# A change to a kernel

A Trainium2 kernel in raw Bass. Each change is traced through the code before it is run; then its result is given, and at the end why.

## The inputs

The reference program's inputs, by name, type and shape:

~~~text
x: float32 [16, 128, 256]
ctx_1024: float32 [16, 128, 256]
L0_attn_rkv_w: float32 [1536, 256]
L0_attn_out_w: float32 [256, 512]
L0_attn_time_decay: float32 [256]
L0_attn_time_first: float32 [256]
L0_attn_time_decay_rev: float32 [256]
L0_attn_time_first_rev: float32 [256]
L0_xattn_Wq: float32 [256, 256]
L0_xattn_bq: float32 [256]
L0_xattn_Wk: float32 [256, 256]
L0_xattn_bk: float32 [256]
L0_xattn_Wv: float32 [256, 256]
L0_xattn_bv: float32 [256]
L0_xattn_Wo: float32 [256, 256]
L0_xattn_bo: float32 [256]
L0_ffn_w_q: float32 [1024, 256]
L0_ffn_w_k: float32 [256, 256]
L0_ffn_w_v: float32 [256, 256]
L0_ffn_w_o: float32 [256, 1024]
L0_ffn_g1: float32 [256]
L0_ffn_g2: float32 [256]
L0_ffn_w_gate: float32 [8, 256]
L0_ffn_w1: float32 [8, 896, 256]
L0_ffn_w3: float32 [8, 896, 256]
L0_ffn_w2: float32 [8, 256, 896]
~~~

## The kernel

This version passes the check below. Parts that the changes do not touch are left out, as marked.

~~~python
from contextlib import ExitStack
import numpy as np
import concourse.bass as bass
from concourse import mybir
F32 = mybir.dt.float32
I32 = mybir.dt.int32
BF16 = mybir.dt.bfloat16
ALU = mybir.AluOpType
ACT = mybir.ActivationFunctionType
AX = mybir.AxisListType
P = 128
B, S, D = 16, 128, 256
TOK = B * S
DC = D // P
GROUPS, GB = 4, 4
# ... lines 16 to 22 left out
E, FFN = 8, 896
FC = FFN // P
LEVELS = 15.0
TILES = 14
NUMBERS = 3 + E
WHOLES = 2 * E
ROWS = P
BLOCKS = (2 * TOK + E * (ROWS - 1)) // ROWS
# ... lines 31 to 35 left out
EPS = 1e-5
C_ID, C_COS, C_SIN, C_MASK, C_BEFORE, C_ONES, C_HEAD = 0, 128, 256, 384, 512, 640, 768
C_IOTA, C_TOKEN, C_LANE = 776, 784, 800
C_PLACE, C_SPARE = 928, 960
C_END = 999
class Steps:
    def __init__(self, eng, sem):
        self.eng, self.sem, self.start, self.base, self.at = eng, sem, 0, 0, 0
    def did(self, ins):
        ins.then_inc(self.sem, 1)
        self.at += 1
    def wait(self):
        self.eng.wait_ge(self.sem, self.base + self.at)
    def turn(self, i, per):
        self.base, self.at = self.start + i * per, 0
    def done(self, turns, per):
        assert self.at == per, f"{self.at} steps a turn, not {per}"
        self.start += turns * per
        self.base, self.at = self.start, 0
# ... lines 55 to 60 left out
class Shared:
    def __init__(self, nc, t, out, top):
        self.nc, self.t, self.out, self.top = nc, t, out, top
        self.steps = {}
        def dram(name, shape, dt=F32):
            return nc.dram_tensor(name, shape, dt, kind="Internal").ap()
        self.numbers_d = dram("numbers_d", (NUMBERS, P, JOB))
        self.levels_d = dram("levels_d", (WHOLES, P, JOB), BF16)
# ... lines 69 to 75 stand in the diff
        self.ident = self.consts[:, C_ID:C_ID + P]
        self.magic = self.buffer(top, "magic", [1])
        self.minus_magic = self.buffer(top, "minus_magic", [1])
        self.minus_half = self.buffer(top, "minus_half", [4])
        self.logits = self.buffer(top, "logits", [B, E])
        self.ident16 = self.buffer(top, "ident16", [P], BF16)
        self.shares = self.buffer(top, "shares", [2, B])
        self.token_of = self.buffer(top, "token_of", [BLOCKS], I32)
# ... lines 84 to 90 left out
        self.row_res = [self.buffer(top, f"row_res{j}", [D]) for j in range(2)]
# ... lines 92 to 104 left out
        self.rows_in = [self.semaphore(f"rows_in{j}") for j in range(2)]
# ... lines 106 to 116 left out
        self.s_consts = self.semaphore("s_consts")
        self.s_fill = self.semaphore("s_fill")
        self.s_held = self.semaphore("s_held")
    def semaphore(self, name):
        return self.top.enter_context(self.nc.semaphore(name))
    def buffer(self, stack, name, shape, dt=F32):
        return stack.enter_context(self.nc.sbuf_tensor(name, [P] + shape, dt))
    def begin(self, sp, stage):
        sp.sem_inc(self.begun, 1)
# ... lines 126 to 136 left out
    def load_cross_weights(self, sp):
# ... lines 138 to 141 left out
        for m in range(2):
            sp.dma_start(self.bias_rows[:, m, :], t["rows"][m:m + 1, :].to_broadcast([P, D])).then_inc(self.cross_loads, 16)
    def load_cross_rows(self, sp, j, n):
        sp.dma_start(self.x_in[j][:, :], self.mixed_d[bass.ds(n * S, S), :]).then_inc(self.rows_in[j], 16)
        sp.dma_start(self.ctx_t[j][:, :, :], self.t["ctx_t"].rearrange("(c p) n -> p c n", p=P)[
            :, :, bass.ds(n * S, S)]).then_inc(self.rows_in[j], 16)
# ... lines 148 to 150 left out
    def load_attend_rows(self, sp, dst, sem, n):
        sp.dma_start(dst[:, :], self.crossed_d[bass.ds(n * S, S), :]).then_inc(sem, 16)
    def load_attend_weights(self, sp):
# ... lines 154 to 158 left out
        for m in range(2):
            sp.dma_start(self.gains[:, m, :], t["rows"][2 + m:3 + m, :].to_broadcast([P, D])).then_inc(self.attend_loads, 16)
MAX, MIN, SCALE, INV, BASE, LOW, HIGH, TMP = range(8)
# ... lines 162 to 167 left out
def group_bias(dve, st, a, spaced):
    def step(ins):
        st.did(ins)
        st.wait()
# ... lines 172 to 174 left out
    st.wait()
# ... lines 176 to 181 left out
def group_steps(dve, st, a, groups):
    def step(ins):
        st.did(ins)
        st.wait()
# ... lines 186 to 190 left out
    step(dve.scalar_tensor_tensor(out=a[:, TMP, :], in0=a[:, MIN, :], scalar=-1.0, in1=a[:, INV, :],
                                  op0=ALU.mult, op1=ALU.mult))
# ... lines 193 to 196 left out
def prep_stage(k):
# ... lines 198 to 212 left out
    TURNS = NUMBERS // 3 - 1
    DVE_TILES = 10
    def in_pipeline(emit, eng, st=None, per=None):
# ... lines 216 to 224 left out
    def sync(sp):
# ... lines 226 to 232 left out
        def element(j, n, more=True, begin=False):
# ... lines 234 to 238 left out
        for j in range(3):
            load(j, j)
            sp.sem_inc(stored[j], 16)
# ... lines 242 to 255 left out
        st = k.steps["dve"]
# ... lines 257 to 273 left out
    def scalar(act):
        def round_levels(j, n):
            act.wait_ge(scale_ready, n + 1)
            for a in range(TILES):
                last = act.activation(level[j][:, a, :], raw[j][:, a, :], ACT.Identity, bias=k.magic[:, :],
                                      scale=stat[j][:, INV, a:a + 1])
            last.then_inc(rounded, 1)
        def take_tiles(j, n, i):
            act.wait_ge(stored[j], 16 * i + 16)
            for b in range(BANKS_JOB):
                tiles = min(4, TILES - 4 * b)
                act.wait_ge(tiles_turned, n * BANKS_JOB + b + 1)
                act.copy(turned[j][:, 4 * b:4 * b + tiles, :],
                         banks[:, 4 * (j % 2) + b, 0:tiles * P].rearrange("p (a b) -> p a b", a=tiles)).then_inc(bank_read, 1)
        def element(j, n, i, more):
            if more > 1:
                round_levels((j + 2) % 3, n + 2)
            take_tiles(j, n, i)
        round_levels(0, 0)
        round_levels(1, 1)
        in_pipeline(element, act)
    def gpsimd(pool):
        def element(j, n, i, more):
            pool.wait_ge(rounded, n + 1)
            pool.sem_inc(k.s_held, 1)
            for a in range(DVE_TILES, TILES):
                last = pool.tensor_scalar(level[j][:, a, :], level[j][:, a, :], stat[j][:, LOW, a:a + 1],
                                          stat[j][:, HIGH, a:a + 1], ALU.max, ALU.min)
            last.then_inc(pool_clipped, 1)
            pool.wait_ge(clipped, n + 1)
            pool.wait_ge(pool_clipped, n + 1)
            pool.sem_inc(k.s_held, 1)
            for a in range(TILES):
                last = pool.tensor_scalar(level[j][:, a, :], level[j][:, a, :], -MAGIC,
                                          stat[j][:, SCALE, a:a + 1], ALU.add, ALU.mult)
            last.then_inc(dequantised, 1)
        pool.sem_inc(dequantised, 3)
        in_pipeline(element, pool)
# ... lines 312 to 325 left out
def mix_stage(k):
# ... lines 327 to 329 left out
    LOADS = 6
    with ExitStack() as own:
        step_decay = k.buffer(own, "step_decay", [UNITS])
        top = [k.buffer(own, f"top{p}", [GB, S + 1]) for p in range(2)]
# ... lines 334 to 363 left out
    def in_groups(emit, eng, st=None, per=None):
# ... lines 365 to 400 left out
        def project(g, u, n, wait=True):
# ... lines 402 to 423 left out
        def step(u, n, g, is_first, is_last):
            if u < 2 or not is_last:
                project(g + (u + 2) // UNITS, (u + 2) % UNITS, n + 2)
            if u == 1 and not is_first:
                copy_rows(g - 1)
                for out in (0, 1):
                    project_out(out, n - 5 + out)
            if u == 2 and not is_first:
                for out in (2, 3):
                    project_out(out, n - 6 + out)
# ... lines 434 to 440 left out
        st = k.steps["act"]
# ... lines 442 to 455 left out
        def step(u, n, g, is_first, is_last):
            if u < 2 or not is_last:
                begin((u + 2) % UNITS, n + 2)
# ... lines 459 to 466 left out
    def gpsimd(pool):
        st = k.steps["pool"]
# ... lines 469 to 487 left out
        def scale(g):
            pool.wait_ge(mix_var, g + 2)
            pool.tensor_tensor(ln_scale[:, :], ln_eps[:, :], k.minus_half[:, 0:GB], ALU.pow).then_inc(mix_scale, 1)
        def step(u, n, g, is_first, is_last):
            if u < 3 or not is_last:
                new_parts((u + 1) % UNITS, n + 1)
            add_old(u, n)
            if u == 2 and not is_first:
                scale(g - 1)
# ... lines 497 to 504 left out
    def vector(dve):
        st = k.steps["dve"]
# ... lines 507 to 555 left out
        def norm_rows(g):
            dve.wait_ge(mix_scale, g + 1)
            dve.wait_ge(mix_stored, 16 * g + 16)
            for b in range(GB):
                last = dve.tensor_scalar(k.mixed[:, b, :], rows_out[:, b, :], ln_mean[:, b, 0:1], ln_scale[:, b:b + 1],
                                         ALU.subtract, ALU.mult)
            last.then_inc(mix_normed, 1)
        def step(u, n, g, is_first, is_last):
            scans(u, n)
            if u < 2 or not is_last:
                gaps((u + 2) % UNITS, n + 2)
            if u == 3 and not is_first:
                norm_rows(g - 1)
            if u and not is_first:
                dve.wait_ge(unit_joined, n - UNITS)
            if u or not is_first:
                finish((u - 1) % UNITS, n - 1)
            if u == 2 and not is_first:
                norm(g - 1)
# ... lines 575 to 601 left out
def cross_stage(k):
# ... lines 603 to 661 left out
    LOADS = 7
    TURNS = B // 2
    TURN, QK, V, SCORES, PROBS_T, HEADS = 0, 1, 2, 3, 5, 7
    joined_read = k.semaphore("joined_read")
    def in_steps(emit, eng, st=None, per=None):
# ... lines 667 to 676 left out
        for j, n, more in ((1, B - 3, 2), (0, B - 2, 1), (1, B - 1, 0)):
# ... lines 678 to 690 left out
        def step(j, n, i, prev, more):
            if more == 2:
                sp.wait_ge(rounded, n + 1)
                k.load_whole(sp, j, n + 2)
                sp.wait_ge(v_ready, n + 1)
                sp.wait_ge(bias_added, n + 1)
                k.load_cross_rows(sp, j, n + 2)
            if more:
                store_steps(1 - j, n + 1)
            if prev:
                store(1 - j, n - 1)
            store_whole(j, n)
# ... lines 703 to 717 left out
    def tensor(pe):
# ... lines 719 to 800 left out
        def step(j, n, i, prev, more):
            def tiles(r):
                turn_whole(j, n, r, min(more, 1))
            scores(j, 1, n)
            if prev:
                turn_heads(1 - j, n - 1, 1)
            turn_probs(0, n)
            if prev:
                join(1 - j, n - 1, 1)
            if more:
                front(1 - j, n + 1, i + 1)
            tiles(0)
            sums(j, 0, n)
            tiles(1)
            turn_probs(1, n)
            if more:
                scores(1 - j, 0, n + 1)
            tiles(2)
            sums(j, 1, n)
            tiles(3)
# ... lines 821 to 825 left out
    def scalar(act):
# ... lines 827 to 833 left out
        def take_qk(j, n):
            act.wait_ge(qk_ready, n + 1)
            for c in range(DC):
                act.activation(k_t[j][:, c, :], banks[:, QK, (DC + c) * P:(DC + c + 1) * P], ACT.Identity,
                               bias=bqk[:, DC + c:DC + c + 1])
            for c in range(DC):
                last = act.activation(q_t[j][:, c, :], banks[:, QK, c * P:(c + 1) * P], ACT.Identity,
                                      bias=bqk[:, c:c + 1])
            last.then_inc(qk_read, 1)
        def soften(h, n):
            act.wait_ge(scores_read, 2 * n + h + 1)
            act.activation(probs[h][:, :, :], probs[h][:, :, :], ACT.Exp, scale=float(XK) ** -0.5).then_inc(exp_ready, 1)
# ... lines 846 to 854 left out
        def round_part(j, n, part):
# ... lines 856 to 859 left out
            for a in ROUND_PARTS[part]:
                last = act.activation(level[j][:, a, :], raw[j][:, a, :], ACT.Identity, bias=stat[j][:, BIAS, a:a + 1],
                                      scale=stat[j][:, INV, a:a + 1])
            if part == 2:
                last.then_inc(rounded, 1)
        def take_whole(j, n, r, i):
# ... lines 866 to 868 left out
            tiles = range(4 * r, min(4 * r + 4, TILES))
            act.copy(whole_t[j][:, tiles.start:tiles.stop, :], banks[:, TURN, 0:len(tiles) * P].rearrange(
                "p (a b) -> p a b", a=len(tiles))).then_inc(whole_read, 1)
        def step(j, n, i, prev, more):
            def tiles(r):
                take_whole(j, n, r, i + 1 - j if prev else 0)
            if prev:
                back(1 - j, n - 1)
            collect(0, n)
            soften(1, n)
            if more:
                take_x(1 - j, n + 1)
            if more:
                round_part(1 - j, n + 1, 0)
                take_qk(1 - j, n + 1)
            tiles(0)
            if more:
                round_part(1 - j, n + 1, 1)
            tiles(1)
            collect(1, n)
            tiles(2)
            if more:
                round_part(1 - j, n + 1, 2)
            tiles(3)
            if more:
                soften(0, n + 1)
# ... lines 895 to 901 left out
    def gpsimd(pool):
        pool.wait_ge(k.begun, k.begins["cross"])
        pool.wait_ge(k.cross_loads, 16 * LOADS)
# ... lines 905 to 915 left out
        def scale(j, n):
            pool.wait_ge(cross_var, n + 1)
            pool.tensor_tensor(ln[j][:, 9:10], ln[j][:, 8:9], k.minus_half[:, 0:1], ALU.pow).then_inc(cross_scale, 1)
        def make_whole(j, n):
            pool.wait_ge(clipped, n + 1)
            pool.sem_inc(k.s_held, 1)
# ... lines 922 to 925 left out
        def step(j, n, i, prev, more):
            make_whole(j, n)
            if prev:
                scale(1 - j, n - 1)
            if more:
                add_bias(1 - j, n + 1, i + 1, not prev)
                spread_keys(1 - j, 0, n + 1)
                spread_keys(1 - j, 1, n + 1)
# ... lines 934 to 938 left out
    def vector(dve):
        st = k.steps["dve"]
# ... lines 941 to 944 left out
        def peaks(h, n):
# ... lines 946 to 948 left out
            st.wait()
            dve.wait_ge(probs_turned, 4 * n + 2 * h + 2)
            dve.tensor_tensor(probs[h][:, :, :], chunk, wide(peak[h][:, :], S), ALU.subtract).then_inc(scores_read, 1)
        def normalise(j, n):
# ... lines 953 to 955 left out
            st.wait()
# ... lines 957 to 964 left out
        def join_norm(j, n, i):
            dve.wait_ge(cross_scale, n + 1)
            dve.wait_ge(k.cross_stored[j], 16 * i + 16)
            dve.tensor_scalar(crossed[j][:, :], joined[j][:, :], ln[j][:, 6:7], ln[j][:, 9:10],
                              ALU.subtract, ALU.mult).then_inc(cross_normed, 1)
# ... lines 970 to 981 left out
        def step(j, n, i, prev, more):
            clip(j, n)
            peaks(1, n)
            if more:
                steps_of(1 - j, n + 1, i + 1 if prev else 0)
            if prev:
                join_stats(1 - j, n - 1)
            if more:
                take_values(1 - j, n + 1)
            if more == 2:
                range_of(j, n + 2, i + 2 - j)
            if more:
                peaks(0, n + 1)
            normalise(j, n)
            if prev:
                join_norm(1 - j, n - 1, i)
        dve.wait_ge(k.begun, k.begins["cross"])
        dve.wait_ge(k.cross_loads, 16 * LOADS)
        dve.sem_inc(joined_read, 1)
        dve.sem_inc(heads_ready, 1)
# ... lines 1002 to 1012 left out
        join_norm(1, B - 1, TURNS - 1)
        st.done(1, st.at)
    return sync, tensor, vector, scalar, gpsimd
def attend_stage(k):
    nc, t, banks = k.nc, k.t, k.banks
    weights, gate_w, gains = k.attend_w, k.gate_w, k.gains
    QKV = (QH + 2 * KVH) * HD
# ... lines 1020 to 1026 stand in the diff
    with ExitStack() as own:
        squares = [k.buffer(own, f"squares{a}", [D]) for a in range(2)]
        rms = [k.buffer(own, f"rms{a}", [3]) for a in range(2)]
        xn = k.buffer(own, "xn", [D])
        xn_t = k.buffer(own, "xn_t", [DC, S])
# ... lines 1032 to 1037 left out
        q_turn = k.buffer(own, "q_turn", [QH, S])
        k_turn = k.buffer(own, "k_turn", [KVH, S])
        probs = k.buffer(own, "att_probs", [QH, S])
# ... lines 1041 to 1046 stand in the diff
        normed = [k.buffer(own, f"normed{j}", [D]) for j in range(2)]
        hn_turn = k.buffer(own, "hn_turn", [DC, S])
        parts = [k.buffer(own, f"normed_parts{j}", [3, D], BF16) for j in range(2)]
        rest = k.buffer(own, "normed_rest", [D])
    names = ("xn_var xn_scale xn_ready xn_turned xn_t_ready kv_ready q_ready roped_q q_rot_ready kv_scaled "
             "kv_rounded k_rot_ready q_turned q_t_ready k_turned k_t_ready scores2 masked peaked exped share_ready probs_ready probs_turned2 "
             "probs_t2 o_summed o_t_ready hidden_ready hn_var hn_scale hn_ready residual_ready hn_turned hn_t_ready logits_ready parts_ready").split()
    s = {n: k.semaphore(n) for n in names}
# ... lines 1055 to 1060 stand in the diff
    HALF_HD = HD // 2
    def in_steps(emit, eng, st=None, per=None):
        for n in range(3):
            emit(n % 2, n, (n - 1) // 2, n, 3)
        if st:
            st.done(1, st.at)
        with eng.Fori(0, TURNS - 3) as i:
# ... lines 1068 to 1073 left out
        for j, n, more in ((1, B - 3, 2), (0, B - 2, 1), (1, B - 1, 0)):
            emit(j, n, (n - 1) // 2, 2, more)
    def sync(sp):
# ... lines 1077 to 1080 left out
        def load_expert(j, n, i):
            sp.dma_start(k.levels[:, bass.ds(n, 1), :].rearrange("p o a -> p (o a)"),
                         k.levels_d[bass.ds(n, 1)].rearrange("o p a -> (o p) a")).then_inc(k.expert_loads, 16)
            sp.dma_start(k.down[:, bass.ds(n, 1), :].rearrange("p o a -> p (o a)"),
                         k.numbers_d[bass.ds(i + 3, 1), :, j * (JOB // 2):(j + 1) * (JOB // 2)].rearrange("o p a -> (o p) a")).then_inc(k.expert_loads, 16)
        def element(j, n, i, rows=True, res=True):
            load_expert(j, n, i)
            sp.wait_ge(s["parts_ready"], n + 3)
# ... lines 1089 to 1094 stand in the diff
                load_row(1 - j, n + 5)
        sp.dma_start(k.level_steps[:, :, :, :].rearrange("p m f c -> p m (f c)"),
# ... lines 1097 to 1102 stand in the diff
            for j in range(2):
                element(j, 2 * i + j, i)
        for n in range(B - 6, B):
            element(n % 2, n, n // 2, n + 5 < B, n + 2 < B)
        for j in range(2):
            sp.wait_ge(attend_stored[j], 16 * TURNS + 16)
    def tensor(pe):
        pe.wait_ge(k.begun, k.begins["attend"])
        pe.wait_ge(k.attend_loads, 16 * LOADS)
# ... lines 1112 to 1179 left out
        def step(j, n, i, prev, more):
            scores(n)
            if prev == 2:
                turn_hn(j, n - 2)
            if more:
                project_kv(n + 1)
            if prev == 2:
                route(n - 2)
            if more:
                project_q(n + 1)
            if more >= 2:
                turn_x(n + 2)
            if prev:
                join(n - 1)
            turn_probs(n)
            if more:
                for m in range(2):
                    turn_q(n + 1, m, more >= 2)
            for m in range(KVH):
                sums(j, n, m)
                if more and m == 0:
                    turn_k(n + 1)
# ... lines 1202 to 1214 left out
    def scalar(act):
        act.wait_ge(k.begun, k.begins["attend"])
        act.wait_ge(k.attend_loads, 16 * LOADS)
# ... lines 1218 to 1220 left out
        def round_kv(n):
            act.wait_ge(s["kv_scaled"], n + 1)
            for a in range(2 * KVH):
                part = banks[:, KV, a * HD:(a + 1) * HD]
                last = act.activation(part, part, ACT.Identity,
                                      bias=kv_stat[:, LOW, a:a + 1], scale=kv_stat[:, INV, a:a + 1])
# ... lines 1227 to 1231 left out
        def take_k(n):
            act.wait_ge(s["k_turned"], n + 1)
            act.copy(k_turn[:, :, :], banks[:, KV, 0:KVH * S].rearrange("p (a s) -> p a s", a=KVH)).then_inc(
# ... lines 1235 to 1253 left out
        def take_logits(n):
            act.wait_ge(s["logits_ready"], n + 1)
            act.copy(k.logits[:, bass.ds(n, 1), :], banks[:, TURN:TURN + 1, D:D + E]).then_inc(k.logits_read, 1)
        def step(j, n, i, prev, more):
            if prev == 2:
                take_hn(n - 2)
                take_logits(n - 2)
            soften(n)
            if more:
                round_kv(n + 1)
            if more >= 2:
                take_x(n + 2)
            take_probs(n)
            if more:
                for m in range(2):
                    take_q(n + 1, m)
            for m in range(KVH):
                take_outputs(n, m)
                if more and m == 0:
                    take_k(n + 1)
        act.sem_inc(k.logits_read, 1)
# ... lines 1275 to 1285 left out
    def gpsimd(pool):
        st = k.steps["pool"]
        pool.wait_ge(k.begun, k.begins["attend"])
        pool.wait_ge(k.attend_loads, 16 * LOADS)
        def rotate(n, m):
            heads = slice(4 * m, 4 * m + 4)
            pool.wait_ge(s["roped_q"], 2 * n + m + 1)
            pool.tensor_tensor(q_rot[:, heads, :], q_rot[:, heads, :], q_sin[:, heads, :],
                               ALU.add).then_inc(s["q_rot_ready"], 1)
# ... lines 1295 to 1304 stand in the diff
            st.did(pool.tensor_copy(parts[j][:, 0, :], normed[j][:, :]))
            st.wait()
            st.did(pool.tensor_tensor(rest[:, :], normed[j][:, :], parts[j][:, 0, :], ALU.subtract))
            st.wait()
            pool.sem_inc(k.s_held, 1)
            st.did(pool.tensor_copy(parts[j][:, 1, :], rest[:, :]))
            st.wait()
            pool.tensor_tensor(parts[j][:, 2, :], rest[:, :], parts[j][:, 1, :], ALU.subtract).then_inc(s["parts_ready"], 1)
        def step(j, n, i, prev, more):
            pool.wait_ge(s["share_ready"], n + 1)
            pool.tensor_tensor(probs[:, :, :], probs[:, :, :], wide(share[:, :], S), ALU.mult).then_inc(s["probs_ready"], 1)
            if more:
                for m in range(2):
                    rotate(n + 1, m)
            if prev:
                scale(1, "hn", n - 1)
# ... lines 1321 to 1327 stand in the diff
        scale(0, "xn", 1)
        for m in range(2):
            rotate(0, m)
# ... lines 1331 to 1337 stand in the diff
        st = k.steps["dve"]
        dve.wait_ge(k.begun, k.begins["attend"])
        dve.wait_ge(k.attend_loads, 16 * LOADS)
        cos, sin = k.consts[:, C_COS:C_COS + HD], k.consts[:, C_SIN:C_SIN + HD]
        mask = k.consts[:, C_MASK:C_MASK + S]
        def mean_square(a, rows, name):
            st.did(dve.tensor_tensor_reduce(squares[a][:, :], rows, rows, 1.0, 0.0, ALU.mult, ALU.add, rms[a][:, 0:1]))
            st.wait()
            dve.tensor_scalar(rms[a][:, 1:2], rms[a][:, 0:1], 1.0 / D, EPS, ALU.mult, ALU.add).then_inc(s[name + "_var"], 1)
# ... lines 1347 to 1367 left out
        def kv_stats(n):
# ... lines 1369 to 1373 left out
            st.wait()
            st.did(dve.tensor_tensor(a[:, TMP, :], a[:, MAX, :], a[:, MIN, :], ALU.subtract))
            st.wait()
            st.did(dve.tensor_scalar(a[:, SCALE, :], a[:, TMP, :], 1e-5, 1.0 / LEVELS, ALU.max, ALU.mult))
            st.wait()
            st.did(dve.reciprocal(a[:, INV, :], a[:, SCALE, :]))
            st.wait()
            st.did(dve.scalar_tensor_tensor(out=a[:, TMP, :], in0=a[:, MIN, :], scalar=-1.0, in1=a[:, INV, :],
                                            op0=ALU.mult, op1=ALU.mult))
            st.wait()
            st.did(dve.tensor_scalar(a[:, BASE, :], a[:, TMP, :], 0.0, LEVELS, ALU.max, ALU.min))
            st.wait()
            dve.tensor_scalar(a[:, LOW, :], a[:, BASE, :], MAGIC, None, ALU.add).then_inc(s["kv_scaled"], 1)
        def kv_scale(j, n):
# ... lines 1388 to 1391 left out
            st.wait()
# ... lines 1393 to 1396 left out
        def rotate_k(j, n):
            keys = kvq[j][:, 0:KVH, :]
            st.wait()
# ... lines 1400 to 1406 left out
            st.wait()
            dve.tensor_tensor(k_rot[:, :, :], k_rot[:, :, :], k_sin[:, :, :], ALU.add).then_inc(s["k_rot_ready"], 1)
        def mask_scores(n):
# ... lines 1410 to 1412 left out
            dve.scalar_tensor_tensor(out=probs[:, :, :], in0=banks[:, Q:Q + 2, :].rearrange("p m (a d) -> p (m a) d", a=4),
                                     scalar=float(HD) ** -0.5, in1=each(mask, QH), op0=ALU.mult, op1=ALU.add).then_inc(s["masked"], 1)
# ... lines 1415 to 1419 left out
        def h_stats(j, n, i):
# ... lines 1421 to 1424 left out
            st.wait()
# ... lines 1426 to 1430 left out
        def step(j, n, i, prev, more):
            mask_scores(n)
            if prev and more >= 2:
                x_norm(j, n + 2)
            if more:
                kv_stats(n + 1)
            shares(n)
            if more:
                for m in range(2):
                    rotate_q(n + 1, m)
                kv_scale(1 - j, n + 1)
                rotate_k(1 - j, n + 1)
            if prev:
                h_stats(1 - j, n - 1, i)
            if more == 3:
                x_stats(1 - j, n + 3, i + 2)
            if prev:
                h_norm(1 - j, n - 1)
# ... lines 1449 to 1465 left out
def route_stage(k):
    nc, t, banks = k.nc, k.t, k.banks
    with ExitStack() as own:
# ... lines 1469 to 1479 left out
        before = k.buffer(own, "before", [E, B])
        per_expert = k.buffer(own, "per_expert", [6, E])
        place = k.buffer(own, "place", [B, E])
        hit = [k.buffer(own, f"hit{m}", [B, E]) for m in range(2)]
        sums = k.buffer(own, "place_sums", [2, B])
        lane = k.buffer(own, "lane", [2, B])
# ... lines 1486 to 1492 stand in the diff
    second_ready = k.semaphore("second_ready")
    second_exped = k.semaphore("second_exped")
    chosen_ready = k.semaphore("chosen_ready")
    counted = k.semaphore("counted")
    blocks_hit = k.semaphore("blocks_hit")
# ... lines 1498 to 1501 left out
    k.tokens_ready = k.semaphore("tokens_ready")
    NEED, BLOCKS_E, UPTO_E, BEGIN, TOTAL, SHIFT = range(6)
    OF_PLACE = banks[:, 1, 0:3 * BLOCKS]
    TOKENS, SHARES, TAKEN = (banks[:, 1, a * BLOCKS:(a + 1) * BLOCKS] for a in range(3))
# ... lines 1506 to 1508 left out
    def tensor(pe):
# ... lines 1510 to 1512 left out
        pe.matmul(ALL, k.consts[:, C_ONES:C_ONES + P], flat, start=True, stop=True).then_inc(counted, 1)
# ... lines 1514 to 1520 left out
    def scalar(act):
        act.wait_ge(second_ready, 1)
        act.activation(second[:, :], peak[:, 1, :], ACT.Exp).then_inc(second_exped, 1)
    def gpsimd(pool):
        for m in range(2):
            pool.wait_ge(blocks_hit, m + 1)
            for times, of in enumerate((k.consts[:, C_PLACE + m * B:C_PLACE + (m + 1) * B], k.shares[:, m, :])):
                last = pool.tensor_tensor(block_hit[:, m, :, times, :], block_hit[:, m, :, 2, :], wide(of, BLOCKS), ALU.mult)
            last.then_inc(numbers_ready, 1)
    def vector(dve):
        st = k.steps["dve"]
        iota = each(k.consts[:, C_IOTA:C_IOTA + E], B)
        def step(ins):
            st.did(ins)
            st.wait()
# ... lines 1536 to 1547 left out
        step(dve.scalar_tensor_tensor(out=other[:, :, :], in0=chosen[0][:, :, :], scalar=LOWEST, in1=less[:, :, :],
                                      op0=ALU.mult, op1=ALU.add))
        choose(1, other[:, :, :])
        dve.tensor_tensor(both[:, :, :], chosen[0][:, :, :], chosen[1][:, :, :], ALU.add).then_inc(chosen_ready, 1)
        dve.sem_inc(second_ready, 1)
# ... lines 1553 to 1568 left out
        step(dve.scalar_tensor_tensor(out=a[:, SHIFT, :], in0=a[:, BEGIN, :], scalar=float(ROWS), in1=before[:, :, 0],
                                      op0=ALU.mult, op1=ALU.subtract))
# ... lines 1571 to 1577 left out
        step(dve.scalar_tensor_tensor(out=lane[:, :, :], in0=block_of[:, :, :], scalar=-float(ROWS), in1=sums[:, :, :],
                                      op0=ALU.mult, op1=ALU.add))
# ... lines 1580 to 1583 left out
        for m in range(2):
            dve.tensor_tensor(row_hit[:, m, :, :], wide(lane[:, m, :], ROWS), each(lanes, B), ALU.is_equal).then_inc(hits_ready, 1)
# ... lines 1586 to 1588 left out
        step(dve.tensor_copy(k.step_pairs[:, :, 0, :], k.level_steps[:, :, :, 0]))
        step(dve.tensor_tensor(passed[:, :, :], wide(blocks, E), each(a[:, UPTO_E, :], BLOCKS), ALU.is_ge))
        step(dve.tensor_reduce(block_sum[:, 0, :], passed[:, :, :], AX.X, ALU.add))
# ... lines 1592 to 1599 stand in the diff
        step(dve.tensor_tensor(target[:, :], target[:, :], TOKENS, ALU.add))
        dve.tensor_copy(k.target_of[:, :], target[:, :]).then_inc(k.tokens_ready, 1)
        st.done(1, st.at)
    return sync, tensor, vector, scalar, gpsimd
def experts_stage(k):
    nc, t, banks = k.nc, k.t, k.banks
    with ExitStack() as own:
        target = [k.buffer(own, f"expert_target{j}", [1], I32) for j in range(2)]
        share = [k.buffer(own, f"expert_share{j}", [1]) for j in range(2)]
        token = [k.buffer(own, f"token{j}", [1], I32) for j in range(2)]
        steps = [k.buffer(own, f"expert_steps{j}", [2, 2, FC]) for j in range(2)]
        rows = [k.buffer(own, f"expert_rows{j}", [3 * DC, P], BF16) for j in range(2)]
# ... lines 1612 to 1617 left out
    rows_in = [k.semaphore(f"expert_rows_in{j}") for j in range(2)]
    steps_ready = k.semaphore("expert_steps_ready")
    target_ready = k.semaphore("target_ready")
    k.scattered = scattered = [k.semaphore(f"scattered{j}") for j in range(2)]
# ... lines 1622 to 1626 left out
    silu_ready = k.semaphore("silu_ready")
# ... lines 1628 to 1631 left out
    TURNS = BLOCKS // 2
    assert BLOCKS % 2
    AHEAD = 4
    def in_steps(emit, eng, st=None, per=None):
# ... lines 1636 to 1660 left out
    def tensor(pe):
# ... lines 1662 to 1668 left out
        def up_product(j, n, f, expert):
            at, before = bank(j, f)
# ... lines 1671 to 1687 left out
        def step(j, n, i, prev, more):
            expert = expert_of(n)
            last_expert = expert_of(n - 1) if prev else None
            pe.wait_ge(parts_ready, n + 1)
            for f in range(FC):
                up_product(j, n, f, expert)
                if prev:
                    down_product(1 - j, n - 1, f, last_expert)
                if more and f == 2:
                    turn(1 - j, n + 1, i + 1 if prev else 0)
# ... lines 1698 to 1706 left out
    def scalar(act):
# ... lines 1708 to 1710 left out
        def first_chunk(j, n, f):
            act.wait_ge(up_summed, FC * n + f + 1)
            at, _ = bank(j, f)
            act.copy(chunk[slot(j, f)][:, :, :], halves(at)[:, :, 0, :]).then_inc(chunk_ready, 1)
        def soften(j, n, f):
            act.wait_ge(gate_ready, FC * n + f + 1 + AHEAD)
            act.activation(silu[slot(j, f)][:, :], gate[slot(j, f)][:, 0, :], ACT.Silu,
                           scale=steps[j][:, 0, 0, f:f + 1]).then_inc(silu_ready, 1)
        def take_y(j, n):
            act.wait_ge(y_summed, n + 1)
            act.wait_ge(target_ready, n + 1)
            act.activation(y[j][:, :], banks[:, Y + j, 0:D], ACT.Copy, scale=share[j][:, :]).then_inc(y_ready, 1)
        def step(j, n, i, prev, more):
            act.wait_ge(steps_ready, n + 1)
            for f in range(FC):
                first_chunk(j, n, f)
                if f:
                    soften(j, n, f - 1)
                if more and f == 4:
                    take_rows(1 - j, n + 1)
            soften(j, n, FC - 1)
            if prev:
                take_y(1 - j, n - 1)
        act.wait_ge(k.tokens_ready, 2)
        act.wait_ge(k.expert_loads, 16 * 4 * E)
        act.sem_inc(y_ready, 2)
# ... lines 1737 to 1739 left out
    def vector(dve):
        def second_chunk(j, n, f):
# ... lines 1742 to 1744 left out
            at, _ = bank(j, f)
# ... lines 1746 to 1754 left out
        def step(j, n, i, prev, more):
            dve.wait_ge(steps_ready, n + 1)
            for f in range(FC):
                second_chunk(j, n, f)
                if f:
                    multiply(j, n, f - 1)
            multiply(j, n, FC - 1)
        dve.sem_inc(gate_ready, AHEAD)
        in_steps(step, dve)
    def gpsimd(pool):
        st = k.steps["pool"]
        def gather(j, n, begin=False):
# ... lines 1767 to 1769 left out
            st.wait()
            pool.sem_inc(k.s_held, 1)
            pool.indirect_dma_start(out=rows[j][:, :, :].rearrange("p a s -> p (a s)"), out_offset=None, in_=k.normed_d,
                                    in_offset=bass.IndirectOffsetOnAxis(ap=token[j][:, :], axis=0)).then_inc(rows_in[j], 16)
        def take_steps(j, n, begin=False):
# ... lines 1775 to 1777 left out
            pool.tensor_copy(steps[j][:, :, :, :].rearrange("p m a f -> p m (a f)"),
                             step_pairs[:, bass.ds(2 * expert, 2), :]).then_inc(steps_ready, 1)
        def aim(j, n, i):
            if not (isinstance(i, int) and i == 0):
                pool.wait_ge(scattered[j], 16 * i)
# ... lines 1783 to 1794 stand in the diff
            if more == 2:
# ... lines 1796 to 1886 stand in the diff
def decoder_layer(nc, t, out):
    with ExitStack() as top:
        k = Shared(nc, t, out, top)
        stages = [stage(k) for stage in STAGES]
        steps = {eng: k.semaphore(f"{eng}_steps") for eng in ("dve", "act", "pool")}
        block = top.enter_context(nc.Block())
        @block.sync
        def _(sp):
            sp.dma_start(k.consts[:, :], t["constants"]).then_inc(k.s_consts, 16)
            sp.wait_ge(k.s_consts, 16)
# ... lines 1897 to 1899 left out
        def _(pe):
            pe.wait_ge(k.s_consts, 16)
# ... lines 1902 to 1904 left out
        def _(dve):
# ... lines 1906 to 1908 left out
            dve.memset(k.minus_half[:, :], -0.5).then_inc(k.s_fill, 1)
            dve.wait_ge(k.s_consts, 16)
# ... lines 1911 to 1913 left out
        def _(act):
            k.steps["act"] = Steps(act, steps["act"])
            act.wait_ge(k.s_consts, 16)
# ... lines 1917 to 1920 left out
        def _(pool):
            k.steps["pool"] = Steps(pool, steps["pool"])
            pool.wait_ge(k.s_consts, 16)
# ... lines 1924 to 1926 left out
def shape_constants():
# ... lines 1928 to 1933 left out
    c[:, C_COS:C_COS + HD] = np.cos(angle)
    c[:, C_SIN:C_SIN + HD] = np.sin(angle) * np.where(np.arange(HD) < HD // 2, -1, 1)
    c[:, C_MASK:C_MASK + S] = np.where(i[:, None] >= i[None, :], 0.0, MASKED)
    c[:, C_BEFORE:C_BEFORE + P] = i[:, None] < i[None, :]
    c[:, C_ONES:C_ONES + P] = 1.0
    c[:, C_HEAD:C_HEAD + QUAD] = i[:, None] // XK % QUAD == np.arange(QUAD)[None, :]
    c[:, C_IOTA:C_IOTA + E] = np.arange(E)
# ... lines 1941 to 1948 stand in the diff
             L0_xattn_Wv, L0_xattn_bv, L0_xattn_Wo, L0_xattn_bo, L0_ffn_w_q, L0_ffn_w_k, L0_ffn_w_v, L0_ffn_w_o,
             L0_ffn_g1, L0_ffn_g2, L0_ffn_w_gate, L0_ffn_w1, L0_ffn_w3, L0_ffn_w2):
    def columns(*vectors):
        return np.concatenate([v.reshape(-1, P) for v in vectors]).T
    qkv = np.concatenate([L0_ffn_w_q, L0_ffn_w_k, L0_ffn_w_v])
    tiles = [qkv.reshape(-1, P, DC, P).transpose(1, 2, 0, 3).reshape(P, -1, P),
# ... lines 1955 to 1990 left out
~~~

## The check

Each version is built for the chip and then run in the instruction-level simulator with its race detector on. The run must end, and the outputs must be finite and agree with the reference within bounds. A version can fail by a data race, a semaphore race, a deadlock, NaN or inf, wrong values, a read of memory that it has not written, or a refusal by the build. The simulator fills memory that was never written with NaN and refuses most reads of bytes that still belong to an earlier tile.

## Change 1, to the kernel above

~~~diff
--- before.py
+++ after.py
@@ -69,7 +69,7 @@
         self.steps_d = dram("steps_d", (WHOLES, P, TILES))
         self.mixed_d = dram("mixed_d", (TOK, D))
         self.crossed_d = dram("crossed_d", (TOK, D))
-        self.chosen_d = dram("chosen_d", (2 * TOK + BLOCKS * ROWS, D))
+        self.summed_d = dram("summed_d", (TOK + ROWS, D))
         self.normed_d = dram("normed_d", (TOK, 3 * D), BF16)
         self.banks = top.enter_context(nc.psum_tensor("banks", [P, 8, 512], F32))
         self.consts = self.buffer(top, "consts", [C_END])
@@ -1020,7 +1020,6 @@
     k.levels = k.buffer(k.top, "levels", [2 * E, JOB], BF16)
     k.down = k.buffer(k.top, "down", [2 * E, JOB // 2])
     k.level_steps = k.buffer(k.top, "level_steps", [2 * E, FC, DC])
-    k.residual = k.buffer(k.top, "residual", [B, D])
     k.step_pairs = k.buffer(k.top, "step_pairs", [2 * E, 2, FC])
     k.expert_loads = k.semaphore("expert_loads")
     k.steps_loaded = k.semaphore("steps_loaded")
@@ -1041,6 +1040,7 @@
         low_peak = k.buffer(own, "low_peak", [QH])
         total = k.buffer(own, "att_total", [QH])
         share = k.buffer(own, "att_share", [QH])
+        residual = [k.buffer(own, f"residual{j}", [D]) for j in range(2)]
         probs_turn = k.buffer(own, "probs_turn", [QH, S])
         o_turn = k.buffer(own, "o_turn", [QH, S])
         hidden = [k.buffer(own, f"hidden{j}", [D]) for j in range(2)]
@@ -1055,6 +1055,7 @@
     k.logits_read = k.semaphore("logits_read")
     row_in, row_res, row_loaded, res_loaded = k.row_in, k.row_res, k.row_loaded, k.res_loaded
     attend_stored = [k.semaphore(f"attend_stored{j}") for j in range(2)]
+    k.summed_in = summed_in = [k.semaphore(f"summed_in{j}") for j in range(2)]
     LOADS, TURNS = 6, B // 2
     TURN, Q, KV, PROBS_T, Q_T = 0, 1, 3, 4, 6
     MAX, MIN, SCALE, INV, BASE, LOW, HIGH, TMP = range(8)
@@ -1089,6 +1090,7 @@
             sp.dma_start(k.normed_d[bass.ds(n * S, S), :], parts[j][:, :, :].rearrange("p a d -> p (a d)")).then_inc(
                 attend_stored[j], 16)
             sp.wait_ge(s["residual_ready"], n + 1)
+            sp.dma_start(k.summed_d[bass.ds(n * S, S), :], residual[j][:, :]).then_inc(summed_in[j], 16)
             if res:
                 k.load_attend_rows(sp, row_res[j], res_loaded[j], n + 2)
             if rows:
@@ -1097,6 +1099,9 @@
                      k.steps_d.rearrange("m p a -> p m a")).then_inc(k.steps_loaded, 16)
         for j in range(2):
             sp.sem_inc(attend_stored[j], 16)
+        sp.wait_ge(k.s_consts, 16)
+        sp.dma_start(k.summed_d[TOK:TOK + ROWS, :], k.consts[:, 0:D]).then_inc(summed_in[0], 16)
+        sp.sem_inc(summed_in[1], 16)
         for n in range(2, 5):
             load_row(n % 2, n)
         with sp.Fori(0, (B - 6) // 2) as i:
@@ -1295,10 +1300,10 @@
         def scale(a, name, n):
             pool.wait_ge(s[name + "_var"], n + 1)
             pool.tensor_tensor(rms[a][:, 2:3], rms[a][:, 1:2], k.minus_half[:, 0:1], ALU.pow).then_inc(s[name + "_scale"], 1)
-        def add_input(j, n):
+        def add_input(j, n, i):
             pool.wait_ge(s["hn_ready"], n + 1)
-            pool.tensor_tensor(k.residual[:, bass.ds(n, 1), :].rearrange("p o d -> p (o d)"), hidden[j][:, :], row_res[j][:, :],
-                               ALU.add).then_inc(s["residual_ready"], 1)
+            pool.wait_ge(summed_in[j], 16 * i + 16)
+            pool.tensor_tensor(residual[j][:, :], hidden[j][:, :], row_res[j][:, :], ALU.add).then_inc(s["residual_ready"], 1)
         def split(j, n, i):
             pool.wait_ge(attend_stored[j], 16 * i + 16)
             pool.sem_inc(k.s_held, 1)
@@ -1321,7 +1326,7 @@
             if more == 3:
                 scale(0, "xn", n + 3)
             if prev:
-                add_input(1 - j, n - 1)
+                add_input(1 - j, n - 1, i)
                 split(1 - j, n - 1, i)
         pool.sem_inc(s["parts_ready"], 2)
         scale(0, "xn", 0)
@@ -1331,7 +1336,7 @@
         scale(0, "xn", 2)
         in_steps(step, pool, st, 2 * 3)
         scale(1, "hn", B - 1)
-        add_input(1, B - 1)
+        add_input(1, B - 1, TURNS - 1)
         split(1, B - 1, TURNS - 1)
         st.done(1, st.at)
     def vector(dve):
@@ -1486,7 +1491,6 @@
         block_of = k.buffer(own, "block_of", [2, B])
         row_hit = k.buffer(own, "row_hit", [2, B, ROWS])
         block_hit = k.buffer(own, "block_hit", [2, B, 3, BLOCKS])
-        empty = k.buffer(own, "empty", [BLOCKS])
         target = k.buffer(own, "target", [BLOCKS])
         passed = k.buffer(own, "passed", [BLOCKS, E])
         block_sum = k.buffer(own, "block_sum", [2, BLOCKS])
@@ -1592,8 +1596,7 @@
         step(dve.tensor_scalar(block_sum[:, 1, :], block_sum[:, 0, :], float(E - 1), None, ALU.min))
         dve.tensor_copy(k.block_expert[:, :], block_sum[:, 1, :]).then_inc(k.blocks_ready, 1)
         dve.wait_ge(tokens_summed, 1)
-        step(dve.tensor_scalar(empty[:, :], TOKENS, float(TOK), float(TOK), ALU.is_ge, ALU.mult))
-        dve.tensor_tensor(k.token_of[:, :], TOKENS, empty[:, :], ALU.subtract).then_inc(k.tokens_ready, 1)
+        dve.tensor_copy(k.token_of[:, :], TOKENS).then_inc(k.tokens_ready, 1)
         dve.tensor_copy(k.share_of[:, :], SHARES)
         step(dve.tensor_scalar(target[:, :], TAKEN, -1.0, 1.0, ALU.mult, ALU.add))
         step(dve.tensor_tensor(target[:, :], target[:, :], k.consts[:, C_SPARE:C_SPARE + BLOCKS], ALU.mult))
@@ -1783,12 +1786,14 @@
             pool.wait_ge(y_ready, n + 1)
             pool.tensor_copy(target[j][:, :], k.target_of[:, bass.ds(n, 1)])
             pool.tensor_copy(share[j][:, :], k.share_of[:, bass.ds(n, 1)]).then_inc(target_ready, 1)
-        def scatter(j, n):
+        def scatter(j, n, i):
             pool.wait_ge(y_ready, n + 3)
             pool.wait_ge(target_ready, n + 1)
+            if j == 1 or not (isinstance(i, int) and i == 0):
+                pool.wait_ge(scattered[1 - j], 16 * i + 16 * j)
             pool.sem_inc(k.s_held, 1)
-            pool.indirect_dma_start(out=k.chosen_d, out_offset=bass.IndirectOffsetOnAxis(ap=target[j][:, :], axis=0),
-                                    in_=y[j][:, :], in_offset=None).then_inc(scattered[j], 16)
+            pool.indirect_dma_start(out=k.summed_d, out_offset=bass.IndirectOffsetOnAxis(ap=target[j][:, :], axis=0),
+                                    in_=y[j][:, :], in_offset=None, compute_op=ALU.add).then_inc(scattered[j], 16)
         def step(j, n, i, prev, more):
             if more:
                 take_steps(1 - j, n + 1, not prev)
@@ -1796,91 +1801,81 @@
                 gather(j, n + 2)
             if prev:
                 aim(1 - j, n - 1, i)
-                scatter(1 - j, n - 1)
+                if not more:
+                    aim(j, n, i + 1 - j)
+                scatter(1 - j, n - 1, i)
         step_pairs = k.step_pairs[:, :, :, :].rearrange("p m a f -> p m (a f)")
         pool.wait_ge(k.tokens_ready, 1)
         gather(0, 0, True)
         gather(1, 1, True)
+        for j in range(2):
+            pool.wait_ge(k.summed_in[j], 16 * (1 + B // 2))
         pool.wait_ge(k.tokens_ready, 2)
         take_steps(0, 0, True)
         in_steps(step, pool, st, 2)
-        aim(0, BLOCKS - 1, TURNS)
-        scatter(0, BLOCKS - 1)
+        scatter(0, BLOCKS - 1, TURNS)
     return sync, tensor, vector, scalar, gpsimd
 def finish_stage(k):
     nc, t = k.nc, k.t
-    GROUP = 4
+    GROUP = 2
     N_GROUPS = B // GROUP
     with ExitStack() as own:
-        moe = k.buffer(own, "finish_moe", [2, B, D])
-        stats = [k.buffer(own, f"finish_stats{j}", [GROUP, 6]) for j in range(2)]
-        mean = [k.buffer(own, f"finish_mean{j}", [GROUP, 2]) for j in range(2)]
-        eps = [k.buffer(own, f"finish_eps{j}", [GROUP]) for j in range(2)]
-        scale = [k.buffer(own, f"finish_scale{j}", [GROUP]) for j in range(2)]
-    moe_in = [k.semaphore(f"finish_moe_in{g}") for g in range(N_GROUPS)]
-    first_added = k.semaphore("finish_first_added")
+        rows = k.buffer(own, "finish_rows", [B, D])
+        stats = k.buffer(own, "finish_stats", [B, 6])
+        mean = k.buffer(own, "finish_mean", [B, 2])
+        eps = k.buffer(own, "finish_eps", [B])
+        minus_mean = k.buffer(own, "finish_minus_mean", [B])
+        scale = k.buffer(own, "finish_scale", [B])
+        bias = k.buffer(own, "finish_bias", [B])
+    LOADS = 4
+    sums_in = [k.semaphore(f"finish_sums_in{m}") for m in range(LOADS)]
     finish_var = k.semaphore("finish_var")
     finish_scale = k.semaphore("finish_scale")
     finish_normed = k.semaphore("finish_normed")
     finish_stored = k.semaphore("finish_stored")
-    h = k.residual
     def tiles(g):
         return slice(GROUP * g, GROUP * (g + 1))
+    def dram_rows(of, at):
+        return of[at.start * P:at.stop * P, :].rearrange("(b p) n -> p b n", p=P)
     def sync(sp):
         for j in range(2):
             sp.wait_ge(k.scattered[j], 16 * len(range(j, BLOCKS, 2)))
-        for g in range(N_GROUPS):
-            for m in range(2):
-                sp.dma_start(moe[:, m, tiles(g), :], k.chosen_d[m * TOK + g * GROUP * P:m * TOK + (g + 1) * GROUP * P, :].rearrange(
-                    "(b p) n -> p b n", p=P)).then_inc(moe_in[g], 16)
+        for m in range(LOADS):
+            at = slice(B // LOADS * m, B // LOADS * (m + 1))
+            sp.dma_start(rows[:, at, :], dram_rows(k.summed_d, at)).then_inc(sums_in[m], 16)
         for g in range(N_GROUPS):
             sp.wait_ge(finish_normed, g + 1)
-            sp.dma_start(k.out[g * GROUP * P:(g + 1) * GROUP * P, :].rearrange("(b p) n -> p b n", p=P),
-                         moe[:, 1, tiles(g), :]).then_inc(finish_stored, 16)
+            sp.dma_start(dram_rows(k.out, tiles(g)), rows[:, tiles(g), :]).then_inc(finish_stored, 16)
         sp.wait_ge(finish_stored, 16 * N_GROUPS)
-    def gpsimd(pool):
-        def add_first(g):
-            pool.wait_ge(moe_in[g], 32)
-            pool.tensor_tensor(moe[:, 0, tiles(g), :], moe[:, 0, tiles(g), :], moe[:, 1, tiles(g), :],
-                               ALU.add).then_inc(first_added, 1)
-        add_first(0)
-        for g in range(N_GROUPS):
-            if g + 1 < N_GROUPS:
-                add_first(g + 1)
-            pool.wait_ge(finish_var, g + 1)
-            pool.tensor_tensor(scale[g % 2][:, :], eps[g % 2][:, :], k.minus_half[:, 0:GROUP], ALU.pow).then_inc(finish_scale, 1)
     def vector(dve):
         st = k.steps["dve"]
-        def norm_stats_of(g):
-            j = g % 2
-            dve.wait_ge(first_added, g + 1)
-            st.did(dve.tensor_tensor(h[:, tiles(g), :], h[:, tiles(g), :], moe[:, 0, tiles(g), :], ALU.add))
-            st.wait()
-            for a in range(GROUP):
-                last = dve.bn_stats(stats[j][:, a, :], h[:, GROUP * g + a, :])
+        for g in range(N_GROUPS):
+            dve.wait_ge(sums_in[GROUP * g * LOADS // B], 16)
+            for b in range(GROUP * g, GROUP * (g + 1)):
+                last = dve.bn_stats(stats[:, b, :], rows[:, b, :])
             st.did(last)
             st.wait()
-            for a in range(GROUP):
-                last = dve.bn_aggr(mean[j][:, a, :], stats[j][:, a, :])
+            for b in range(GROUP * g, GROUP * (g + 1)):
+                last = dve.bn_aggr(mean[:, b, :], stats[:, b, :])
             st.did(last)
             st.wait()
-            dve.tensor_scalar(eps[j][:, :], mean[j][:, :, 1], EPS, None, ALU.add).then_inc(finish_var, 1)
-        def norm_rows(g):
-            j = g % 2
-            dve.wait_ge(finish_scale, g + 1)
-            for a in range(GROUP):
-                last = dve.tensor_scalar(moe[:, 1, GROUP * g + a, :], h[:, GROUP * g + a, :], mean[j][:, a, 0:1],
-                                         scale[j][:, a:a + 1], ALU.subtract, ALU.mult)
+            dve.tensor_scalar(eps[:, tiles(g)], mean[:, tiles(g), 1], EPS, None, ALU.add).then_inc(finish_var, 1)
+            dve.tensor_scalar(minus_mean[:, tiles(g)], mean[:, tiles(g), 0], -1.0, None, ALU.mult).then_inc(finish_var, 1)
+        st.done(1, st.at)
+    def gpsimd(pool):
+        st = k.steps["pool"]
+        for g in range(N_GROUPS):
+            pool.wait_ge(finish_var, 2 * g + 2)
+            st.did(pool.tensor_tensor(scale[:, tiles(g)], eps[:, tiles(g)], k.minus_half[:, 0:GROUP], ALU.pow))
+            st.wait()
+            pool.tensor_tensor(bias[:, tiles(g)], minus_mean[:, tiles(g)], scale[:, tiles(g)], ALU.mult).then_inc(finish_scale, 1)
+    def scalar(act):
+        for g in range(N_GROUPS):
+            act.wait_ge(finish_scale, g + 1)
+            for b in range(GROUP * g, GROUP * (g + 1)):
+                last = act.activation(rows[:, b, :], rows[:, b, :], ACT.Identity, bias=bias[:, b:b + 1], scale=scale[:, b:b + 1])
             last.then_inc(finish_normed, 1)
-        norm_stats_of(0)
-        for g in range(N_GROUPS):
-            if g + 1 < N_GROUPS:
-                norm_stats_of(g + 1)
-            norm_rows(g)
-        st.done(1, st.at)
     def tensor(pe):
-        pass
-    def scalar(act):
         pass
     return sync, tensor, vector, scalar, gpsimd
 STAGES = (prep_stage, mix_stage, cross_stage, attend_stage, route_stage, experts_stage, finish_stage)
@@ -1941,8 +1936,8 @@
     c[:, C_TOKEN:C_TOKEN + B] = i[:, None] + P * np.arange(B)[None, :]
     c[:, C_LANE:C_LANE + P] = i
     for m in range(2):
-        c[:, C_PLACE + m * B:C_PLACE + (m + 1) * B] = i[:, None] + P * np.arange(B)[None, :] + m * TOK
-    c[:, C_SPARE:C_SPARE + BLOCKS] = 2 * TOK + i[:, None] + P * np.arange(BLOCKS)[None, :]
+        c[:, C_PLACE + m * B:C_PLACE + (m + 1) * B] = i[:, None] + P * np.arange(B)[None, :]
+    c[:, C_SPARE:C_SPARE + BLOCKS] = TOK + i[:, None]
     return c
 def laid_out(x, ctx_1024, L0_attn_rkv_w, L0_attn_out_w, L0_attn_time_decay, L0_attn_time_first,
              L0_attn_time_decay_rev, L0_attn_time_first_rev, L0_xattn_Wq, L0_xattn_bq, L0_xattn_Wk, L0_xattn_bk,
~~~

### Trace

1. Hunks in order.
- `summed_d` (2176 x 256) replaces `chosen_d`.
- `k.residual` (16 KiB, top stack) goes; two 1 KiB `residual{j}` enter attend's `own`, between `att_share` and `probs_turn`.
- Semaphores `summed_in[0..1]` are added.
- `element` stores `residual[j]` to `summed_d`; a preamble stores `consts[:, 0:D]` into the spare rows.
- `add_input` gains `i` and a wait.
- Route drops `empty`; `token_of` is a plain copy.
- `scatter` adds into `summed_d`, with a wait on the other semaphore; the last `aim` moves.
- `finish_stage` is rewritten around `rows`, with ACT normalising.
- `C_PLACE` loses `m * TOK`; `C_SPARE` becomes `TOK + i`.

2. Are the indices in bounds? TOK is 2048 and BLOCKS is (4096 + 8*127)//128 = 39. A taken slot's TOKENS is now a token in 0..2047, so the copy to `token_of` needs no subtraction. `target` is (1 - TAKEN) * SPARE + TOKENS: the token for a taken slot, 2048 + partition for an empty one. The largest is 2175, the last row of `summed_d`. In bounds.

3. Can one scatter repeat an index? The Trainium skill's DMA page warns that a repeated index in one accumulating scatter loses an addend. A block belongs to one expert, `choose(1, ...)` masks the first choice, and spare rows differ by partition. Unique in each DMA.

4. Are the scatters ordered among themselves? The same page says an accumulating DMA must wait for the earlier one. `aim(1 - j, n - 1, i)` waits `scattered[1-j] >= 16 * i`, so for block nn, i = nn//2. Block 0 has no extra wait; block 1 (j=1, i=0) waits `scattered[0] >= 16`; block 2 waits `scattered[1] >= 16`; block 21 (i=10) waits `scattered[0] >= 176`, its 11 even predecessors; block 38 (i=19) waits `scattered[1] >= 304`, all 19 odd blocks. Serial throughout. Accumulate is issued from GpSimd, which that page requires.

5. Does the moved `aim` hang? In the last step n=38, j=0, more=0: `aim(0, 38, 19)` waits `scattered[0] >= 304`, met by even blocks 0..36, the last issued one step earlier. It waits `y_ready >= 39`: the initial 2 plus `take_y` 0..36. Then `scatter(1, 37, 18)` waits `y_ready >= 40`, which ACT supplies from `take_y(37)` with `target_ready >= 38`. No cycle. The final `scatter(0, 38, 19)` needs `y_ready >= 41` and `target_ready >= 39`, both supplied.

6. The `summed_in` counts. Preamble: 16 on each. `add_input(nn)` waits 16*(nn//2) + 16: 16 for nn=0 and 1, 32 for nn=2, 128 for nn=14 and 15. The store for nn waits `residual_ready >= nn + 1`, so no two DMAs on one semaphore are in flight together: the store of 2 cannot issue until pool has seen 32. The final total is 16 + 8*16 = 144, equal to `16 * (1 + B // 2)`. `add_input` precedes `split` on pool, so sync's `parts_ready` then `residual_ready` waits make no cycle.

7. The spare rows' source: `consts[:, 0:256]` is loaded under `s_consts`, which sync waits for again. Finite identity and cosine values go to rows that finish never loads.

8. Who ends the reads of `residual[j]` by the last stores? The old buffer was on the top stack and outlived every stage. The new ones are in `own`, so after `with ExitStack() as own` closes, their bytes are free for route's `own`. For n=14 and 15 sync issues `sp.dma_start(k.summed_d[...], residual[j][:, :])`, then only `sp.wait_ge(attend_stored[j], 16 * TURNS + 16)`. That semaphore counts the `normed_d` stores, which are issued before the residual stores. The skill's DMA page says DMAs of one queue do not order each other, so those waits say nothing about `summed_in[j]` at 144.

9. Does something later wait for 144 before route writes? `add_input(14)` and `add_input(15)` wait for only 128. The 144 wait is in the experts' `gpsimd`, after `pool.wait_ge(k.tokens_ready, 1)`, hence after route's vector work up to `token_of`. `summed_in` is a new name, so no unchanged left-out line can wait on it under that name. Even if a left-out `begin` gates route behind sync, sync has not waited for these two DMAs.

10. Do the bytes overlap? Both `own` stacks open over the same top stack as far as the printed lines show. Attend ahead of `residual0`: squares 2048, rms 24, xn 1024, xn_t 1024, `q_turn` and `att_probs` at 4096 each (eight heads, from `a=4` over two banks), `k_turn` about 1024, about 96 of small ones: about 13.4 KB plus lines 1032 to 1037, which are not shown and hold at least q_rot, q_sin, kvq, k_rot, k_sin and kv_stat, about 14 to 15 KB by their uses. So `residual` sits near 28 to 30 KB. Route prints 512 + 192 + 512 + 1024 + 3*128 + 16384 (`row_hit`) + 14976 (`block_hit`) = 33984 bytes through `block_hit`, plus the left-out buffers before it. Route covers the 28 to 30 KB range, most likely with `block_hit`. The exact offset depends on left-out lines, but staying clear would take about 6 KB or more beyond that estimate.

11. So DVE and pool writes to `block_hit` (or DVE writes to `row_hit`) meet the last residual stores' reads with no ordering. In time the stores may well finish first; the order is nevertheless not enforced by any semaphore.

12. Finish. Group g waits `sums_in[g//2]`, and load m covers tiles 4m to 4m+3: group 0 uses load 0, group 7 (tiles 14, 15) load 3. `finish_var` rises by 2 a group, and pool waits 2g + 2 up to 16. `scale` is waited on through `st` before `bias`, whose increment releases ACT. ACT overwrites `rows` in place only after DVE's statistics through that chain; stores follow `finish_normed`. GROUP=2 fits `minus_half` [4]. The value is (x - mean) * scale. Sound.

13. Space shrinks; semaphores grow by one net, with a total that cannot be formed here.

14. Weighing: indices, accumulation order, counts and finish all close. The fault met first is step 8's: the last two `residual` stores read recycled bytes that route rewrites before any wait for 144. It rests on the estimated overlap in step 10, and would be reported as a data race.

Verdict before the run: it fails with a data race (chance of passing: 36 in 100).

### Result

The version failed with a data race.

~~~text
RaceCondition: Single-core race (core 0)
WRITE(block_hit) without proper synchronization with prior op READ(residual1) that updates summed_in1 to 144, but this WRITE only waited on summed_in1 >= 128. The prior op is SDMA packets on HWDGE queue of SP (qSPDynamicHW) engines 0,1,2,3,4,5,6,7,8,9,10,11,12,13,14,15 (#243 on engine 0).
Prior Instruction I-540 :  SP DMACopy wait:S[residual_ready]>=16 out=[dt.float32@summed_d_set+491520:[[256, 128], [1, 256]]] in=[dt.float32@residual1_set:[[256, 128], [1, 256]]] queue=qSPDynamicHW mode=Copy oob_is_err=True cce_op=AluOpType.bypass single_packet=False ant_dge_precooked=True  update:S[summed_in1]+=16
Current Instruction I-6480 : DVE TensorTensor wait:S[dve_steps]>=551 out=[dt.float32@block_hit_set+78:[[3744, 128], [117, 16], [1, 39]]] in=[dt.float32@block_of_set:[[32, 128], [1, 16], [0, 39]], dt.float32@consts_set+800:[[999, 128], [0, 16], [1, 39]]] op=AluOpType.is_equal  update:S[blocks_hit]++1
~~~

## Trying a fix

Steps 8 to 11 already found this fault. The message's `residual1` read is step 8's store of tile 15, which brings `summed_in1` to 144; its `block_hit` write is DVE's, covered only by step 9's wait for 128. Route's DVE must wait for both 144 counts before writing.

~~~diff
--- before.py
+++ after.py
@@ -1535,4 +1535,6 @@
         st = k.steps["dve"]
         iota = each(k.consts[:, C_IOTA:C_IOTA + E], B)
+        for j in range(2):
+            dve.wait_ge(k.summed_in[j], 16 * (1 + B // 2))
         def step(ins):
             st.did(ins)
~~~

DVE now waits for all nine increments on each `summed_in` before route's first vector write, which covers both residual tiles whichever route buffer lies over them. Pool and ACT writes in route follow DVE's `blocks_hit` and `second_ready`. The stores need only attend's work, which DVE has issued by then, so no cycle arises. No space or semaphore is added. The remaining risk is a second fault hidden in the scatters, the rewritten finish or left-out lines. Chance of passing: 86 in 100.

The patched version passed the check.

The run confirms that waiting for both `summed_in` counts at the start of route's `vector` removes the race; the patched version was not run on a chip. The patch cures the fault and keeps the change whole. It gives up the overlap of route's vector work with tile 15's residual store. "Route's DVE must wait" is too narrow: buffers outside `own` would do as well. The `residual0` half was not tested alone.

## Why change 1 failed

The rule is from the Trainium skill's DMA page: a DMA has finished once its own semaphore has its full increment; the completion of an earlier DMA on the same queue proves nothing about it. In the first kernel `k.residual` was on `k.top`, and no printed DMA read it.

A chip has the same missing order: a store delayed that long would put route's data into `summed_d`. No chip was run, and the intervening work makes it improbable.

The trace in hindsight. The forecast was right. Steps 8 and 9 decided it, and for tile 15 both hold: the lifetime under `own`, and 128 waited against 144. For tile 14 step 8 says too much. Tile 15's `normed_d` store, which sync waits for, is issued after tile 14's residual store, not before it. On a ring that both use, a later packet's write comes after an earlier packet's read, so that wait does bear on the read of `residual0`. Whether route comes behind it is not printed. The message settles step 10's open doubt: the overlap is real, with `block_hit`, which that step had reached by estimating left-out buffers. The message names `residual1` only. The last printed wait on `summed_in[0]` ahead of route is also 128, but no run tells whether `residual0` races too; the patched version waits for both.

To carry over. When a buffer that a DMA reads moves from a long-lived stack to a stage's own stack, check that the DMA's read is ordered before the next stage's first write to the freed bytes. A wait on that DMA's own semaphore, at its final count, is the plain way; a wait on an earlier DMA of the queue is not enough.
